# A change to a kernel

A Trainium2 kernel in raw Bass. Each change is traced through the code before it is run; then its result is given, and at the end why.

## The inputs

From the reference program:

~~~python
kernel_name = 'mk_adj_resnorm_d2_adj_64_5a3f1b'
~~~

The reference program's inputs, by name, type and shape:

~~~text
x: float32 [8, 3000, 64]
adj: float32 [8, 3000, 3000]
L0_gnn_kernel: float32 [4, 64, 16]
L0_gnn_attention_kernel: float32 [4, 64, 16]
L0_gnn_attention_kernel_2: float32 [4, 64, 16]
L0_gnn_bias: float32 [1, 1, 4, 16]
L1_gnn_Wm0: float32 [64, 64]
L1_gnn_Ws0: float32 [64, 64]
L1_gnn_b0: float32 [64]
L1_gnn_Wm1: float32 [64, 64]
L1_gnn_Ws1: float32 [64, 64]
L1_gnn_b1: float32 [64]
L1_gnn_Wm2: float32 [64, 64]
L1_gnn_Ws2: float32 [64, 64]
L1_gnn_b2: float32 [64]
~~~

## The kernel

This version passes the check below. Parts that the changes do not touch are left out, as marked.

~~~python
from contextlib import ExitStack
import concourse.bass as bass
from concourse import mybir
F32 = mybir.dt.float32
BF16 = mybir.dt.bfloat16
FP8 = mybir.dt.float8e4
U8 = mybir.dt.uint8
ALU = mybir.AluOpType
ACT = mybir.ActivationFunctionType
AX = mybir.AxisListType
B, N, F = 8, 3000, 64
H, D = 4, 16
HD = H * D
P = 125
T = N // P
CT = 4
C = CT * P
NC = N // C
PIECE = 2 * C
NJ = N // PIECE
BPP = PIECE // P
LAYERS = 3
PAIRS = H // 2
KS = 6 * D
KX = KS + 2
V = D + 1
UNITS = CT * NJ * H
assert UNITS == T * PAIRS == T // 2 * 4
PIECES = CT * NJ
GROUPS = 3
GROUP_UNITS = UNITS // GROUPS
LAG = 5
BIG = 2.0 ** 35
ONE8 = 56.0
EPS = 1e-5
NEG = -3.0e38
PART_S = (0, 0, 1, 1, 0, 2)
PART_O = (0, 1, 0, 1, 2, 0)
# ... lines 39 to 41 left out
        step = (t + 1) * NJ * H + 3
# ... lines 43 to 45 left out
PLAN = turn_plan()
assert PLAN[-1][1:] == ("mask", PIECES - 1, 0)
def back(k, n):
    return k - n if isinstance(k, int) else (k[0], k[1] - n)
def exists(k):
    return not isinstance(k, int) or 0 <= k < NC
def slot(k, n):
    return k % n if isinstance(k, int) else (k[0] + k[1] % n) % n
def upto(b, k, per, i):
    if isinstance(k, int):
        return b * (NC * per) + (k * per + i)
    return (b * NC + k[0]) * per + (k[1] * per + i)
def upto_b(b, k, per, i):
    if isinstance(k, int):
        return (b * NC + k) * per + i
    return (b * NC + k[0]) * per + (k[1] * per + i)
def first_tile(k):
    return k * CT if isinstance(k, int) else k[0] * CT + k[1] * CT
def plan_of(k):
    return [t for t in PLAN if exists(back(k, t[3]))]
def unit_b(k, x):
    c, u = (back(k, 1), x) if x >= 0 else (back(k, 2), x + UNITS)
    return (c, u) if exists(c) else (None, -1)
def build(nc, x, adj, kernel, att1, att2, bias, wm, ws, bb, out):
    scratch = nc.dram_tensor("scratch", (3, 2 * HD, N), BF16, kind="Internal").ap()
    with ExitStack() as ctx:
        def sb(name, shape, dt):
            return ctx.enter_context(nc.sbuf_tensor(name, shape, dt))
        def psum(name, shape, dt):
            return ctx.enter_context(nc.psum_tensor(name, shape, dt))
        def sem(name):
            return ctx.enter_context(nc.semaphore(name))
        AT = sb("AT", [P, T, N], U8)
        MT = sb("MT", [P, 2, T, C], BF16)
        FO = sb("FO", [KX, H, N], BF16)
        FS = sb("FS", [KS, 3, H, C], BF16)
        FQ = sb("FQ", [KX, 2, H, C], BF16)
        A32 = sb("A32", [P, 2, PIECE], F32)
        M16 = sb("M16", [P, 3, PIECE], BF16)
        E = sb("E", [128, 4, PIECE], F32)
        VA = sb("VA", [P, T, H, V], F32)
        OT = sb("OT", [128, 512], F32)
        ON = sb("ON", [P, CT, H, V], F32)
        H0 = sb("H0", [P, T, HD], F32)
# ... lines 90 to 100 left out
        HT = sb("HT", [128, N // 2], F32)
        X = sb("X", [P, T * F], F32)
        WD = sb("WD", [128, 2 * LAYERS, 128], F32)
        bcol = sb("bcol", [128, LAYERS], F32)
        mean = sb("mean", [P, T], F32)
        var = sb("var", [P, T], F32)
        std = sb("std", [P, T], F32)
        rstd = sb("rstd", [P, T], F32)
        work = MT[:, 1, :, :].rearrange("p t c -> p (t c)")
        M3 = work[:, 0:2 * T * 3 * F].rearrange("p (s t a f) -> p s t a f", s=2, a=3, f=F)
        assert 2 * T * 3 * F <= T * C
        REST = OT[0:P, :]
        HALF = T // 2
        X1 = X[:, :].rearrange("p (t f) -> p t f", f=F)
        X1_by_tile = X[:, :].rearrange("p (i h f) -> p h i f", h=2, f=F)
        TMP = H0[:, :, :]
        TMP_by_half = TMP.rearrange("p (h i) f -> p h i f", h=2)
        free = E[:, :, :].rearrange("p s c -> p (s c)")
        at = 0
        xin = free[0:P, at:at + CT * F].rearrange("p (t f) -> p t f", f=F)
        at += CT * F
# ... lines 122 to 127 left out
        WL = MT[0:F, 1, :, :].rearrange("p t c -> p (t c)").bitcast(F32)[:, 0:2 * LAYERS * 2 * F].rearrange(
            "p (m i c) -> p m i c", m=2 * LAYERS, i=2)
        pA = psum("pA", [128, 2, 512], F32)
        pB = psum("pB", [128, 2, 2, 512], F32)
# ... lines 132 to 164 left out
        placed = {"mask": sem("mask_placed"), "shift": sem("shift_placed"), "result": sem("result_placed")}
        at_done = sem("at_done")
        sm_full = sem("sm_full")
# ... lines 168 to 172 left out
        fin = sem("fin")
        x_res = sem("x_res")
        ln1 = sem("ln1")
        ln2 = sem("ln2")
        std_done = sem("std_done")
        x1_done = sem("x1_done")
        xt_full = sem("xt_full")
        ht_done = sem("ht_done")
        mp_full = sem("mp_full")
        m3_high = sem("m3_high")
        m3_rest = sem("m3_rest")
        m3_mid = sem("m3_mid")
        m3_done = sem("m3_done")
        acc_full = sem("acc_full")
        yt_full = sem("yt_full")
        y_done = sem("y_done")
        y_out = sem("y_out")
        passed = sem("passed")
        x_v = x.rearrange("b (t p) f -> b p t f", p=P)
        out_v = out.rearrange("b (t p) f -> b p t f", p=P)
        adj_v = adj.rearrange("b (t p) (j c) -> b t j p c", p=P, c=PIECE)
        scr_v = scratch.rearrange("a p n -> p a n")
        id_p = ident[0:P, 0:P]
        id16 = ident16[0:P, 0:P]
        def banks(ap):
            return ap.rearrange("p (a c) -> p a c", a=2)
        def two_places(k, u):
            return isinstance(k, int) and (k == 0 or k == 1 and u <= LAG)
# ... lines 201 to 209 left out
        PER_CHUNK = {"mask": PIECES, "shift": CT, "result": 1}
        def nth(b, k, kind, i):
            return upto(b, k, PER_CHUNK[kind], i + 1)
        N_CONST = 5
        SLOTS = 3 * T
        GROUP = T // GROUPS
        STEP_FROM = 4 * SLOTS + 36
        STEP_EVERY = 12
        def apart(eng):
            eng.sem_inc(passed, 1)
        block = ctx.enter_context(nc.Block())
        @block.sync
        def _(sp):
# ... lines 223 to 232 left out
            def projections(b, run):
                for c in range(NC):
                    if c >= 1:
                        sp.wait_ge(x_turned, upto(run, c, 1, 0))
                        apart(sp)
                    sp.dma_start(xin, x_v[b, :, CT * c:CT * c + CT, :]).then_inc(x_in, 16)
                    if c >= 1:
                        store_parts(run, c - 1)
                store_parts(run, NC - 1)
# ... lines 242 to 245 left out
            def load_queries(k, slot):
                for g in range(6):
                    sp.dma_start(FS[D * g:D * g + D, slot, :, :],
                                 scratch[PART_S[g], 0:HD, bass.ds(k * C, C)].rearrange(
                                     "(h d) n -> d h n", h=H)).then_inc(fs_in, 16)
            def load_rows(b, run, k):
                for p in range(PIECES):
                    sp.wait_ge(m16_ready, upto(run, k, PIECES, p + 1))
                    apart(sp)
                    sp.dma_start(A32[:, p % 2, :], adj_v[b, first_tile(k) + p // NJ, p % NJ]
                                 ).then_inc(a_in[p % 2], 16)
            def start_graph(b, run):
                projections(b, run)
                sp.wait_ge(scr_out, (run + 1) * (16 * NC))
                apart(sp)
                for g in range(6):
                    sp.dma_start(FO[D * g:D * g + D, :, :],
                                 scratch[PART_O[g], HD:2 * HD, :].rearrange("(h d) n -> d h n", h=H)
                                 ).then_inc(fo_in, 16)
                load_queries(0, 0)
                load_rows(b, run, 0)
            start_graph(0, 0)
            for b in range(B):
                load_queries(1, 1)
                load_rows(b, b, 1)
                load_queries(2, 2)
                with sp.Fori(2, NC - 1) as k:
                    load_rows(b, b, (k, 0))
                    sp.wait_ge(sm_full, upto(b, (k, -1), UNITS, 0))
                    apart(sp)
                    load_queries(k + 1, (k + 1) % 3)
                sp.wait_ge(y_out, (b + 1) * 16)
                apart(sp)
                sp.dma_start(X1, x_v[b]).then_inc(x_res, 16)
                load_rows(b, b, NC - 1)
                sp.wait_ge(sx_full, (b + 1) * (NC * UNITS))
                apart(sp)
                sp.wait_ge(pv_done, (b + 1) * (NC * T))
                apart(sp)
                start_graph((b + 1) % B, b + 1)
        @block.tensor
        def _(pe):
            mm = nc.tensor.matmul
# ... lines 289 to 295 left out
            def turn_x(n):
                pe.wait_ge(x_in, n * 16 + 16)
                apart(pe)
                for t in range(CT):
                    last = nc.tensor.transpose(pX[0:F, P * t:P * t + P], xin[:, t, :], id_p)
                last.then_inc(x_turned, 1)
            def project(n):
                pe.wait_ge(x_sb, n + 1)
                if not (isinstance(n, int) and n == 0):
                    pe.wait_ge(rest_done, n)
                mm(pP[:, 0:C], wqk[:, :], xT, start=True, stop=True).then_inc(proj_full, 1)
            def project_values(n):
                if not (isinstance(n, int) and n == 0):
                    pe.wait_ge(val_done, n)
                for t in range(CT):
                    last = mm(pV[0:P, F * t:F * t + F], xT[:, P * t:P * t + P], wv[:, :],
                              start=True, stop=True)
                last.then_inc(val_full, 1)
            def scores_a(b, k, u):
                t, j, h = u // (NJ * H), u // H % NJ, u % H
                if u == 0:
                    pe.wait_ge(fs_in, upto(b, k, 96, 96))
                if not two_places(k, u):
                    pe.wait_ge(max_done, upto(b, k, UNITS, u + 1))
                elif k == 1 or u >= 2:
                    pe.wait_ge(max_done, upto(b, k, UNITS, u))
                elif u == 0:
                    pe.wait_ge(fo_in, (b + 1) * 96)
                for a in range(2):
                    last = mm(bank_a(k, u)[0:P, a, 0:C], FS[:, slot(k, 3), h, P * t:P * t + P],
                              FO[0:KS, h, PIECE * j + C * a:PIECE * j + C * a + C], start=True, stop=True)
                last.then_inc(sn_full, 1)
# ... lines 328 to 351 left out
            def scores_b(b, k, u):
                i, pair = u // PAIRS, u % PAIRS
                place = place_alone(k, u)
                if place < 2:
                    pe.wait_ge(exp_done, upto_b(b, k, UNITS, u + 1))
                elif place == 2:
                    pe.wait_ge(max_done, upto(b, NC, UNITS, 1))
                else:
                    pe.wait_ge(exp_done, upto_b(b, k, UNITS, u))
                for a in range(2):
                    h = 2 * pair + a
                    last = mm(bank_b(k, u)[0:P, a, 0:C], FO[0:KS, h, P * i:P * i + P], FS[:, slot(k, 3), h, :],
                              start=True, stop=True)
                last.then_inc(sm_full, 1)
            def exponent_b(b, k, u):
# ... lines 367 to 371 left out
                for a in range(2):
                    h = 2 * pair + a
                    last = mm(bank_b(k, u)[0:P, a, 0:C], FO[0:KX, h, P * i:P * i + P], FQ[:, slot(k, 2), h, :],
                              start=False, stop=True, skip_group_check=True)
                last.then_inc(sx_full, 1)
            def values_b(b, k, i):
                pe.wait_ge(exp_done, upto_b(b, k, UNITS, 2 * i + 4))
                if i == 0 and not (isinstance(k, int) and k == 0):
                    pe.wait_ge(ot_done, upto(b, k, 1, 0))
                for h in range(H):
                    last = mm(pO[32 * h:32 * h + V, 0:C], VA[:, i, h, :],
                              E[0:P, (2 * i + h // 2) % 4, C * (h % 2):C * (h % 2) + C],
                              start=(i == 0), stop=(i == T - 1))
                last.then_inc(pv_done, 1)
            def step(b, k, r):
                c, u = unit_b(k, r - LAG - 2)
                if c is not None:
                    exponent_b(b, c, u)
                v, w = unit_b(k, r - LAG - 5)
                values = v is not None and w % 2 == 0
                alone = not exists(k)
                if values and not alone:
                    values_b(b, v, w // 2)
                for n, at in enumerate(plan_of(k)):
                    if at[0] == r:
                        turn(b, k, n)
                if exists(k) and r < UNITS:
                    scores_a(b, k, r)
                c, u = unit_b(k, r - LAG)
                if c is not None:
                    scores_b(b, c, u)
                if values and alone:
                    values_b(b, v, w // 2)
            def body(b, k, steps=UNITS):
                for r in range(steps):
                    step(b, k, r)
            def messages(b, l, j):
                n = b * (LAYERS * GROUPS) + l * GROUPS + j
                pe.wait_ge(ht_done, b * (GROUPS * (LAYERS + 1)) + l * GROUPS + j + 1)
                pe.wait_ge(m3_rest, n)
                apart(pe)
                for i in range(CT):
                    last = mm(pM[0:P, 128 * i:128 * i + 128], HT[:, C * j + P * i:C * j + P * i + P],
                              WD[:, LAYERS + l, :], start=True, stop=True)
                last.then_inc(mp_full, 1)
            def turn_back(b, j):
# ... lines 418 to 420 left out
                else:
                    pe.wait_ge(ln2, b * (8 * GROUPS) + 8 * (j - 1) + 1)
                apart(pe)
                for i in range(CT):
                    last = nc.tensor.transpose(pM[0:P, 128 * i:128 * i + 128], HT[:, C * j + P * i:C * j + P * i + P],
                                               ident[:, :])
                last.then_inc(yt_full, 1)
            def between(b, l, j, s):
                if l == 0:
                    c = b * NC + (NC + 2 * j + s // 36)
                    if s % 36 == 4:
                        turn_x(c)
                    if s % 36 == 14:
                        project(c)
                    if s % 36 == 22:
                        project_values(c)
                    if j == 0 and s in (2, 26):
                        messages(b, 0, 1 + s // 24)
                if j >= 1 and s == 10:
                    if l + 1 < LAYERS:
                        messages(b, l + 1, j - 1)
                    else:
                        turn_back(b, j - 1)
                if j == 0 and l >= 1 and s == 10:
                    messages(b, l, GROUPS - 1)
                at = (l * GROUPS + j) * SLOTS + s - STEP_FROM
                if at >= 0 and at % STEP_EVERY == 0 and at // STEP_EVERY < UNITS // 2:
                    if at == 0:
                        pe.wait_ge(rest_done, b * NC + (NC + NC))
                        pe.wait_ge(val_done, b * NC + (NC + NC))
                    for r in (0, 1):
                        step(b + 1, 0, at // STEP_EVERY * 2 + r)
            def convolutions(b):
                pe.wait_ge(x1_done, b + 1)
                apart(pe)
                pe.wait_ge(at_done, (b + 1) * T)
                apart(pe)
                for j in range(GROUPS):
                    bank = (pA[:, 0, :], pA[:, 1, :], pB[:, 1, 0, :])[j]
                    for i in range(CT):
                        last = nc.tensor.transpose(bank[:, P * i:P * i + P],
                                                   X[:, (CT * j + i) * 2 * F:(CT * j + i + 1) * 2 * F], id_p)
                    last.then_inc(xt_full, 1)
                messages(b, 0, 0)
                for l in range(LAYERS):
                    for j in range(GROUPS):
                        n = b * (LAYERS * GROUPS) + l * GROUPS + j
                        bank = pAcc[:, (l * GROUPS + j) % 2, :]
                        pe.wait_ge(ht_done, b * (GROUPS * (LAYERS + 1)) + l * GROUPS + j + (2 if l or j == 2 else 1))
                        apart(pe)
                        for s in range(SLOTS):
                            between(b, l, j, s)
                            t, a = s // 3, s % 3
                            if j == 0 and s % (3 * GROUP) == 0:
                                pe.wait_ge(m3_done, b * (LAYERS * GROUPS) + l * GROUPS + t // GROUP + 1)
                                apart(pe)
                            tile = t // 2 + HALF * (t % 2)
                            for h in range(2):
                                last = mm(bank[F * h:F * h + F, 0:C], M3[:, l % 2, t, a, :],
                                          AT[:, tile, N // 2 * h + C * j:N // 2 * h + C * j + C].bitcast(FP8),
                                          start=(s == 0), stop=(s == SLOTS - 1), skip_group_check=True)
                            if s == 0:
                                mm(bank[:, 0:C], WD[:, l, :], HT[:, C * j:C * j + C], start=False, stop=False,
                                   skip_group_check=True)
                        last.then_inc(acc_full, 1)
                turn_back(b, GROUPS - 1)
# ... lines 487 to 493 left out
            for b in range(B):
# ... lines 495 to 497 left out
                body(b, NC)
                body(b, NC + 1, LAG + 6)
                convolutions(b)
                pe.wait_ge(ln2, (b + 1) * (8 * GROUPS) - 7)
        @block.vector
        def _(dve):
            v = nc.vector
# ... lines 505 to 514 left out
            def split(n):
                dve.wait_ge(high_done, n + 1)
                if not (isinstance(n, int) and n == 0):
                    dve.wait_ge(parts_done, n)
                v.tensor_tensor(rest, pP[:, 0:C], parts[:, 0, :], ALU.subtract).then_inc(rest_done, 1)
                dve.wait_ge(rest_done, n + 1)
                v.tensor_copy(parts[:, 1, :], rest).then_inc(mid_done, 1)
                dve.wait_ge(mid_done, n + 1)
                v.tensor_tensor(parts[:, 2, :], rest, parts[:, 1, :], ALU.subtract).then_inc(parts_done, 1)
# ... lines 524 to 576 left out
            def step(b, k, r):
                since, t = (r + 1) % (NJ * H), (r + 1) // (NJ * H) - 1
                c = k if t >= 0 else back(k, 1)
                here = exists(c) and r < UNITS
                if exists(k) and r < UNITS:
                    maximum_a(b, k, r)
                if here and since == 2:
                    shift_step(b, c, t % CT, 2)
                c2, u = unit_b(k, r - LAG)
                if c2 is not None:
                    relu_b(b, c2, u)
                if here and since <= 2:
                    shift_step(b, c, t % CT, (0, 1, 3)[since])
                if 0 <= r - LAG - 6 < 5 and exists(back(k, 2)):
                    finish_step(b, back(k, 2), r - LAG - 6)
            def body(b, k, steps=UNITS):
                for r in range(steps):
                    step(b, k, r)
            def layernorm_step(i, xq, q, n, m, sem, other, squares, dst, order, done):
                shape = [P, q.stop - q.start, F]
                def bc(s):
                    return s[:, q].unsqueeze(2).broadcast_to(shape)
                if i == 7:
                    dve.wait_ge(std_done, m)
                elif i > 0:
                    dve.wait_ge(sem, n + i)
                if i == 0:
                    v.tensor_tensor(xq, other, xq, ALU.add).then_inc(sem, 1)
                if i == 1:
                    v.tensor_reduce(mean[:, q], xq, AX.X, ALU.add).then_inc(sem, 1)
                if i == 2:
                    v.tensor_scalar(mean[:, q], mean[:, q], 1.0 / F, None, ALU.mult).then_inc(sem, 1)
                if i == 3:
                    v.tensor_tensor(xq, xq, bc(mean), ALU.subtract).then_inc(sem, 1)
                if i == 4:
                    v.tensor_tensor(squares, xq, xq, ALU.mult).then_inc(sem, 1)
                if i == 5:
                    v.tensor_reduce(var[:, q], squares, AX.X, ALU.add).then_inc(sem, 1)
                if i == 6:
                    v.tensor_scalar(var[:, q], var[:, q], 1.0 / F, EPS, ALU.mult, ALU.add).then_inc(sem, 1)
                if i == 7:
                    v.reciprocal(rstd[:, q], std[:, q]).then_inc(sem, 1)
                if i == 8:
                    v.tensor_tensor(dst, xq.rearrange(order, h=2), bc(rstd).rearrange(order, h=2), ALU.mult).then_inc(done, 1)
            def first_layernorm(b, i):
                layernorm_step(i, H0[:, :, :], slice(0, T), b * 8, b * (GROUPS + 1) + 1, ln1, X1, X1,
                               X1_by_tile, "p (h i) f -> p h i f", x1_done)
            def second_layernorm(b, g, i):
                if i == 0:
                    dve.wait_ge(yt_full, b * GROUPS + g + 1)
                q = slice(g * GROUP, (g + 1) * GROUP)
                layernorm_step(i, X1[:, q, :], q, b * (8 * GROUPS) + 8 * g, b * (GROUPS + 1) + g + 2, ln2,
                               pM[0:P, :].rearrange("p (t f) -> p t f", f=F), REST.rearrange("p (t f) -> p t f", f=F),
                               TMP_by_half[:, :, CT * g:CT * g + CT, :], "p (i h) f -> p h i f", y_done)
            def split_messages(b, l, j):
                n = b * (LAYERS * GROUPS) + l * GROUPS + j + 1
                high, mid, low = (M3[:, l % 2, GROUP * j:GROUP * j + GROUP, a, :] for a in range(3))
                left = REST.rearrange("p (t f) -> p t f", f=F)
                dve.wait_ge(m3_high, n)
                v.tensor_tensor(left, pM[0:P, :].rearrange("p (t f) -> p t f", f=F), high, ALU.subtract
                                ).then_inc(m3_rest, 1)
                dve.wait_ge(m3_rest, n)
                v.tensor_copy(mid, left).then_inc(m3_mid, 1)
                dve.wait_ge(m3_mid, n)
                v.tensor_tensor(low, left, mid, ALU.subtract).then_inc(m3_done, 1)
            def between(b, l, j, s):
                if l == 0:
                    if s % 36 == 22:
                        split(b * NC + (NC + 2 * j + s // 36))
                    if j == 0 and s in (2, 26):
                        split_messages(b, 0, 1 + s // 24)
                if j >= 1 and s == 10 and l + 1 < LAYERS:
                    split_messages(b, l + 1, j - 1)
                if j == 0 and l >= 1 and s == 10:
                    split_messages(b, l, GROUPS - 1)
                at = (l * GROUPS + j) * SLOTS + s - STEP_FROM
                if at >= 0 and at % STEP_EVERY == 0 and at // STEP_EVERY < UNITS // 2:
                    for r in (0, 1):
                        step(b + 1, 0, at // STEP_EVERY * 2 + r)
                if l == LAYERS - 1 and j >= 1 and s % 6 == 0 and s >= 12:
                    i = s // 6 - 2
                    if i <= 6:
                        second_layernorm(b, j - 1, i)
                    elif i - 1 in (7, 8):
                        second_layernorm(b, j - 1, i - 1)
            def convolutions(b):
                split_messages(b, 0, 0)
                for l in range(LAYERS):
                    for j in range(GROUPS):
                        for s in range(SLOTS):
                            between(b, l, j, s)
            for c in range(NC):
                split(c)
            body(0, 0)
            for b in range(B):
                body(b, 1)
                dve.wait_ge(y_out, (b + 1) * 16)
                apart(dve)
                for k in range(2, NC):
                    body(b, k)
                body(b, NC)
                body(b, NC + 1, LAG + 11)
                dve.wait_ge(x_res, (b + 1) * 16)
                dve.wait_ge(fin, (b + 1) * (5 * NC))
                for i in range(9):
                    first_layernorm(b, i)
                convolutions(b)
                for i in range(9):
                    second_layernorm(b, GROUPS - 1, i)
        @block.scalar
        def _(act):
            cp = nc.scalar.copy
            act.wait_ge(consts, N_CONST)
            act.wait_ge(w_turned, 1)
            for i in range(2):
                cp(WD[F * i:F * i + F, :, F * i:F * i + F],
                   pA[F * i:F * i + F, 0, 0:2 * LAYERS * F].rearrange("p (m c) -> p m c", c=F)).then_inc(w_placed, 1)
            def projection(n, tiles):
                act.wait_ge(x_turned, n + 1)
                if not (isinstance(n, int) and n == 0):
                    act.wait_ge(val_full, n)
                cp(xT, pX[0:F, 0:C]).then_inc(x_sb, 1)
                act.wait_ge(proj_full, n + 1)
                if not (isinstance(n, int) and n == 0):
                    act.wait_ge(scr_out, n * 16)
                cp(parts[:, 0, :], pP[:, 0:C]).then_inc(high_done, 1)
                act.wait_ge(val_full, n + 1)
                cp(VA[:, tiles, :, 0:D], pV[0:P, 0:CT * F].rearrange("p (t h d) -> p t h d", t=CT, h=H)
                   ).then_inc(val_done, 1)
# ... lines 706 to 724 left out
            def step(b, k, r):
                for n, at in enumerate(plan_of(k)):
                    if at[0] == r:
                        empty(b, k, n)
                c, u = unit_b(k, r - LAG - 1)
                if c is not None:
                    exp_b(b, c, u)
                if r == LAG + 3 and exists(back(k, 2)):
                    act.wait_ge(pv_done, upto(b, back(k, 1), T, 0))
                    cp(OT[:, 0:C], pO[:, 0:C]).then_inc(ot_done, 1)
            def body(b, k, steps=UNITS):
                for r in range(steps):
                    step(b, k, r)
            def root(sem, n, q):
                act.wait_ge(sem, n)
                nc.scalar.activation(std[:, q], var[:, q], ACT.Sqrt).then_inc(std_done, 1)
            def root2(b, g):
                root(ln2, b * (8 * GROUPS) + 8 * g + 7, slice(g * T // GROUPS, (g + 1) * T // GROUPS))
            def high_part(b, l, j):
                act.wait_ge(mp_full, b * (LAYERS * GROUPS) + l * GROUPS + j + 1)
                cp(M3[:, l % 2, GROUP * j:GROUP * j + GROUP, 0, :], pM[0:P, :].rearrange("p (t f) -> p t f", f=F)
                   ).then_inc(m3_high, 1)
            def between(b, l, j, s):
                if l == 0:
                    c = 2 * j + s // 36
                    if s % 36 == 22:
                        projection(b * NC + (NC + c), slice(CT * c, CT * c + CT))
                    if j == 0 and s in (2, 26):
                        high_part(b, 0, 1 + s // 24)
                if j >= 1 and s == 10 and l + 1 < LAYERS:
                    high_part(b, l + 1, j - 1)
                if j == 0 and l >= 1 and s == 10:
                    high_part(b, l, GROUPS - 1)
                if l == LAYERS - 1 and j >= 1 and s == 50:
                    root2(b, j - 1)
            def convolutions(b):
                for j in range(GROUPS):
                    bank = (pA[:, 0, :], pA[:, 1, :], pB[:, 1, 0, :])[j]
                    act.wait_ge(xt_full, b * GROUPS + j + 1)
                    cp(HT[:, C * j:C * j + C], bank[:, 0:C]).then_inc(ht_done, 1)
                high_part(b, 0, 0)
                for l in range(LAYERS):
                    for j in range(GROUPS):
                        for s in range(SLOTS):
                            between(b, l, j, s)
                            at = (l * GROUPS + j) * SLOTS + s - STEP_FROM
                            if at >= 0 and at % STEP_EVERY == 0 and at // STEP_EVERY < UNITS // 2:
                                for r in (0, 1):
                                    step(b + 1, 0, at // STEP_EVERY * 2 + r)
                        act.wait_ge(acc_full, b * (LAYERS * GROUPS) + l * GROUPS + j + 1)
                        nc.scalar.activation(HT[:, C * j:C * j + C], pAcc[:, (l * GROUPS + j) % 2, 0:C],
                                             ACT.Relu if l < LAYERS - 1 else ACT.Identity,
                                             bias=bcol[:, l:l + 1]).then_inc(ht_done, 1)
            for c in range(NC):
                projection(c, slice(CT * c, CT * c + CT))
            body(0, 0)
            for b in range(B):
                body(b, 1)
                for k in range(2, NC):
                    body(b, k)
                body(b, NC)
                body(b, NC + 1, LAG + 6)
                root(ln1, b * 8 + 7, slice(0, T))
                convolutions(b)
                root2(b, GROUPS - 1)
                act.wait_ge(y_done, (b + 1) * GROUPS)
                apart(act)
                act.dma_start(out_v[b], TMP).then_inc(y_out, 16)
            act.wait_ge(y_out, (B + 1) * 16)
        @block.gpsimd
        def _(pool):
            g = nc.gpsimd
            g.memset(ident[:, :], 0.0).then_inc(ident_step, 1)
            pool.wait_ge(ident_step, 1)
            g.affine_select(out=ident[:, :], in_=ident[:, :], compare_op=ALU.not_equal, fill=1.0, base=0,
                            pattern=[[-1, 128]], channel_multiplier=1).then_inc(ident_step, 1)
            pool.wait_ge(ident_step, 2)
            g.tensor_copy(ident16[:, :], ident[:, :]).then_inc(ident_step, 1)
            def quarter(b, k):
                pool.wait_ge(fs_in, upto(b, k, 96, 96))
                if k >= 2:
                    pool.wait_ge(sx_full, upto(b, back(k, 1), UNITS, 0))
                apart(pool)
                g.tensor_scalar(FQ[0:KS, slot(k, 2), :, :], FS[:, slot(k, 3), :, :], 0.25, 1.0, ALU.mult, ALU.mult
                                ).then_inc(fq_ready, 1)
            def mask(b, k, p):
                pool.wait_ge(a_in[p % 2], upto(b, k, 8 * PIECES, (p // 2 + 1) * 16))
                if p >= 3:
                    pool.wait_ge(max_done, upto(b, k, UNITS, (p - 2) * H + 1))
                    pool.wait_ge(turned["mask"], nth(b, k, "mask", p - 3))
                elif k >= 1:
                    pool.wait_ge(max_done, upto(b, back(k, 1), UNITS, (p - 2 + PIECES) * H + 1))
                    pool.wait_ge(turned["mask"], nth(b, k, "mask", p - 3))
                apart(pool)
                g.tensor_scalar(M16[:, p % 3, :], A32[:, p % 2, :], -1.0, BIG, ALU.add, ALU.mult
                                ).then_inc(m16_ready, 1)
            def adjacency8(b, k, t):
                pool.wait_ge(placed["mask"], nth(b, k, "mask", NJ * t + NJ - 1))
                q = C * k + P * t
                apart(pool)
                g.tensor_scalar(AT[:, :, q:q + P], MT[:, slot(k, 2), :, P * t:P * t + P], ONE8 / BIG, ONE8,
                                ALU.mult, ALU.add).then_inc(at_done, 1)
            def chunk(b, k):
                for p in range(PIECES):
                    if k >= 1 and p % NJ == NJ - 1 and p >= 2 * NJ - 1:
                        adjacency8(b, k, p // NJ - 1)
                    mask(b, k, p)
                    if p == 4:
                        quarter(b, k)
                    if k == 1 and 3 <= p < 3 + CT:
                        if p == 3:
                            pool.wait_ge(y_out, (b + 1) * 16)
                        adjacency8(b, 0, p - 3)
                if k >= 1:
                    adjacency8(b, k, CT - 1)
            chunk(0, 0)
            for b in range(B):
                for k in range(1, NC):
                    chunk(b, k)
                chunk(b + 1, 0)
_INS = ["x", "adj", "L0_gnn_kernel", "L0_gnn_attention_kernel", "L0_gnn_attention_kernel_2", "L0_gnn_bias",
        "L1_gnn_Wm0", "L1_gnn_Ws0", "L1_gnn_b0", "L1_gnn_Wm1", "L1_gnn_Ws1", "L1_gnn_b1",
        "L1_gnn_Wm2", "L1_gnn_Ws2", "L1_gnn_b2"]
def kernel(**inputs):
# ... lines 849 to 853 left out
    for name in _INS:
        a = np.ascontiguousarray(inputs[name])
        arrays[f"in_{name}"] = a
        args[name] = nc.dram_tensor(f"in_{name}", a.shape, mybir.dt.from_np(a.dtype), kind="ExternalInput").ap()
    out = nc.dram_tensor("out_0", (B, N, F), F32, kind="ExternalOutput").ap()
# ... lines 859 to 865 left out
~~~

## The check

Each version is built for the chip and then run in the instruction-level simulator with its race detector on. The run must end, and the outputs must be finite and agree with the reference within bounds. A version can fail by a data race, a semaphore race, a deadlock, NaN or inf, wrong values, a read of memory that it has not written, or a refusal by the build. The simulator fills memory that was never written with NaN and refuses most reads of bytes that still belong to an earlier tile.

## Change 1, to the kernel above

~~~diff
--- before.py
+++ after.py
@@ -109,12 +109,15 @@
         work = MT[:, 1, :, :].rearrange("p t c -> p (t c)")
         M3 = work[:, 0:2 * T * 3 * F].rearrange("p (s t a f) -> p s t a f", s=2, a=3, f=F)
         assert 2 * T * 3 * F <= T * C
+        SQUARES = MT[:, 0, :, :].rearrange("p t c -> p (t c)").bitcast(F32)[:, 0:CT * F].rearrange(
+            "p (t f) -> p t f", f=F)
         REST = OT[0:P, :]
         HALF = T // 2
         X1 = X[:, :].rearrange("p (t f) -> p t f", f=F)
         X1_by_tile = X[:, :].rearrange("p (i h f) -> p h i f", h=2, f=F)
         TMP = H0[:, :, :]
         TMP_by_half = TMP.rearrange("p (h i) f -> p h i f", h=2)
+        H0_by_half = H0[:, :, :].rearrange("p (h i) f -> p h i f", h=2)
         free = E[:, :, :].rearrange("p s c -> p (s c)")
         at = 0
         xin = free[0:P, at:at + CT * F].rearrange("p (t f) -> p t f", f=F)
@@ -173,6 +176,7 @@
         fin = sem("fin")
         x_res = sem("x_res")
         ln1 = sem("ln1")
+        rstd_done = sem("rstd_done")
         ln2 = sem("ln2")
         std_done = sem("std_done")
         x1_done = sem("x1_done")
@@ -250,10 +254,16 @@
                                      "(h d) n -> d h n", h=H)).then_inc(fs_in, 16)
             def load_rows(b, run, k):
                 for p in range(PIECES):
+                    if k == 1 and p == 3 and b >= 1:
+                        store_result(b - 1)
                     sp.wait_ge(m16_ready, upto(run, k, PIECES, p + 1))
                     apart(sp)
                     sp.dma_start(A32[:, p % 2, :], adj_v[b, first_tile(k) + p // NJ, p % NJ]
                                  ).then_inc(a_in[p % 2], 16)
+            def store_result(b):
+                sp.wait_ge(y_done, (b + 1) * GROUPS)
+                apart(sp)
+                sp.dma_start(out_v[b], TMP).then_inc(y_out, 16)
             def start_graph(b, run):
                 projections(b, run)
                 sp.wait_ge(scr_out, (run + 1) * (16 * NC))
@@ -269,20 +279,24 @@
                 load_queries(1, 1)
                 load_rows(b, b, 1)
                 load_queries(2, 2)
-                with sp.Fori(2, NC - 1) as k:
-                    load_rows(b, b, (k, 0))
-                    sp.wait_ge(sm_full, upto(b, (k, -1), UNITS, 0))
+                for k in range(2, NC - 1):
+                    load_rows(b, b, k)
+                    sp.wait_ge(sm_full, upto(b, k - 1, UNITS, 0))
                     apart(sp)
                     load_queries(k + 1, (k + 1) % 3)
                 sp.wait_ge(y_out, (b + 1) * 16)
                 apart(sp)
-                sp.dma_start(X1, x_v[b]).then_inc(x_res, 16)
+                for h in range(2):
+                    sp.dma_start(X1_by_tile[:, h, :, :], x_v[b, :, HALF * h:HALF * h + HALF, :]).then_inc(x_res, 16)
                 load_rows(b, b, NC - 1)
                 sp.wait_ge(sx_full, (b + 1) * (NC * UNITS))
                 apart(sp)
                 sp.wait_ge(pv_done, (b + 1) * (NC * T))
                 apart(sp)
-                start_graph((b + 1) % B, b + 1)
+                if b + 1 < B:
+                    start_graph(b + 1, b + 1)
+            store_result(B - 1)
+            sp.wait_ge(y_out, (B + 1) * 16)
         @block.tensor
         def _(pe):
             mm = nc.tensor.matmul
@@ -376,8 +390,10 @@
                 last.then_inc(sx_full, 1)
             def values_b(b, k, i):
                 pe.wait_ge(exp_done, upto_b(b, k, UNITS, 2 * i + 4))
-                if i == 0 and not (isinstance(k, int) and k == 0):
+                if i == 0 and k >= 1:
                     pe.wait_ge(ot_done, upto(b, k, 1, 0))
+                if i == 0 and k == 0 and b >= 1:
+                    pe.wait_ge(ln2, b * (8 * GROUPS) - 7)
                 for h in range(H):
                     last = mm(pO[32 * h:32 * h + V, 0:C], VA[:, i, h, :],
                               E[0:P, (2 * i + h // 2) % 4, C * (h % 2):C * (h % 2) + C],
@@ -390,13 +406,13 @@
                 v, w = unit_b(k, r - LAG - 5)
                 values = v is not None and w % 2 == 0
                 alone = not exists(k)
+                if exists(k) and r < UNITS:
+                    scores_a(b, k, r)
                 if values and not alone:
                     values_b(b, v, w // 2)
                 for n, at in enumerate(plan_of(k)):
                     if at[0] == r:
                         turn(b, k, n)
-                if exists(k) and r < UNITS:
-                    scores_a(b, k, r)
                 c, u = unit_b(k, r - LAG)
                 if c is not None:
                     scores_b(b, c, u)
@@ -426,7 +442,7 @@
                                                ident[:, :])
                 last.then_inc(yt_full, 1)
             def between(b, l, j, s):
-                if l == 0:
+                if l == 0 and b + 1 < B:
                     c = b * NC + (NC + 2 * j + s // 36)
                     if s % 36 == 4:
                         turn_x(c)
@@ -434,8 +450,13 @@
                         project(c)
                     if s % 36 == 22:
                         project_values(c)
-                    if j == 0 and s in (2, 26):
-                        messages(b, 0, 1 + s // 24)
+                if l == 0 and j == 0:
+                    if s == 2:
+                        messages(b, 0, 1)
+                    if s == 24:
+                        turn_nodes(b, 2)
+                    if s == 36:
+                        messages(b, 0, 2)
                 if j >= 1 and s == 10:
                     if l + 1 < LAYERS:
                         messages(b, l + 1, j - 1)
@@ -444,23 +465,27 @@
                 if j == 0 and l >= 1 and s == 10:
                     messages(b, l, GROUPS - 1)
                 at = (l * GROUPS + j) * SLOTS + s - STEP_FROM
-                if at >= 0 and at % STEP_EVERY == 0 and at // STEP_EVERY < UNITS // 2:
+                if b + 1 < B and at >= 0 and at % STEP_EVERY == 0 and at // STEP_EVERY < UNITS // 2:
                     if at == 0:
                         pe.wait_ge(rest_done, b * NC + (NC + NC))
                         pe.wait_ge(val_done, b * NC + (NC + NC))
                     for r in (0, 1):
                         step(b + 1, 0, at // STEP_EVERY * 2 + r)
+            def turn_nodes(b, j):
+                pe.wait_ge(x1_done, b * (GROUPS + 1) + (j + 1 if j < 2 else GROUPS + 1))
+                apart(pe)
+                bank = (pA[:, 0, :], pA[:, 1, :], pB[:, 1, 0, :])[j]
+                for i in range(CT):
+                    last = nc.tensor.transpose(bank[:, P * i:P * i + P],
+                                               X[:, (CT * j + i) * 2 * F:(CT * j + i + 1) * 2 * F], id_p)
+                last.then_inc(xt_full, 1)
             def convolutions(b):
-                pe.wait_ge(x1_done, b + 1)
-                apart(pe)
                 pe.wait_ge(at_done, (b + 1) * T)
                 apart(pe)
-                for j in range(GROUPS):
-                    bank = (pA[:, 0, :], pA[:, 1, :], pB[:, 1, 0, :])[j]
-                    for i in range(CT):
-                        last = nc.tensor.transpose(bank[:, P * i:P * i + P],
-                                                   X[:, (CT * j + i) * 2 * F:(CT * j + i + 1) * 2 * F], id_p)
-                    last.then_inc(xt_full, 1)
+                turn_nodes(b, 0)
+                turn_nodes(b, 1)
+                pe.wait_ge(placed["result"], nth(b, NC - 1, "result", 0))
+                apart(pe)
                 messages(b, 0, 0)
                 for l in range(LAYERS):
                     for j in range(GROUPS):
@@ -498,7 +523,6 @@
                 body(b, NC)
                 body(b, NC + 1, LAG + 6)
                 convolutions(b)
-                pe.wait_ge(ln2, (b + 1) * (8 * GROUPS) - 7)
         @block.vector
         def _(dve):
             v = nc.vector
@@ -618,14 +642,53 @@
                     v.reciprocal(rstd[:, q], std[:, q]).then_inc(sem, 1)
                 if i == 8:
                     v.tensor_tensor(dst, xq.rearrange(order, h=2), bc(rstd).rearrange(order, h=2), ALU.mult).then_inc(done, 1)
-            def first_layernorm(b, i):
-                layernorm_step(i, H0[:, :, :], slice(0, T), b * 8, b * (GROUPS + 1) + 1, ln1, X1, X1,
-                               X1_by_tile, "p (h i) f -> p h i f", x1_done)
+            def center_nodes(b, c, i):
+                half, at = c // GROUPS, CT * (c % GROUPS)
+                q = slice(CT * c, CT * c + CT)
+                xq = H0[:, q, :]
+                if i == 0:
+                    if c == 0:
+                        dve.wait_ge(x_res, (b + 1) * 32)
+                    dve.wait_ge(fin, (b * NC + c + 1) * 5)
+                else:
+                    dve.wait_ge(ln1, (b * NC + c) * 7 + i)
+                if i == 0:
+                    v.tensor_tensor(xq, X1_by_tile[:, half, at:at + CT, :], xq, ALU.add).then_inc(ln1, 1)
+                if i == 1:
+                    v.tensor_reduce(mean[:, q], xq, AX.X, ALU.add).then_inc(ln1, 1)
+                if i == 2:
+                    v.tensor_scalar(mean[:, q], mean[:, q], 1.0 / F, None, ALU.mult).then_inc(ln1, 1)
+                if i == 3:
+                    v.tensor_tensor(xq, xq, mean[:, q].unsqueeze(2).broadcast_to([P, CT, F]), ALU.subtract
+                                    ).then_inc(ln1, 1)
+                if i == 4:
+                    if c == 0:
+                        dve.wait_ge(at_done, b * T + (NC - 1) * CT)
+                    v.tensor_tensor(SQUARES, xq, xq, ALU.mult).then_inc(ln1, 1)
+                if i == 5:
+                    v.tensor_reduce(var[:, q], SQUARES, AX.X, ALU.add).then_inc(ln1, 1)
+                if i == 6:
+                    v.tensor_scalar(var[:, q], var[:, q], 1.0 / F, EPS, ALU.mult, ALU.add).then_inc(ln1, 1)
+            def invert_std(b, late):
+                dve.wait_ge(std_done, b * (GROUPS + 2) + late + 1)
+                q = slice(CT * (NC - 1), T) if late else slice(0, CT * (NC - 1))
+                v.reciprocal(rstd[:, q], std[:, q]).then_inc(rstd_done, 1)
+            def scale_nodes(b, c, both):
+                half, at = c // GROUPS, CT * (c % GROUPS)
+                dve.wait_ge(rstd_done, b * 2 + (2 if c == NC - 1 else 1))
+                if both:
+                    scale = rstd[:, :].rearrange("p (h i) -> p h i", h=2)[:, :, at:at + CT]
+                    v.tensor_tensor(X1_by_tile[:, :, at:at + CT, :], H0_by_half[:, :, at:at + CT, :],
+                                    scale.unsqueeze(3).broadcast_to([P, 2, CT, F]), ALU.mult).then_inc(x1_done, 1)
+                else:
+                    q = slice(CT * c, CT * c + CT)
+                    v.tensor_tensor(X1_by_tile[:, half, at:at + CT, :], H0[:, q, :],
+                                    rstd[:, q].unsqueeze(2).broadcast_to([P, CT, F]), ALU.mult).then_inc(x1_done, 1)
             def second_layernorm(b, g, i):
                 if i == 0:
                     dve.wait_ge(yt_full, b * GROUPS + g + 1)
                 q = slice(g * GROUP, (g + 1) * GROUP)
-                layernorm_step(i, X1[:, q, :], q, b * (8 * GROUPS) + 8 * g, b * (GROUPS + 1) + g + 2, ln2,
+                layernorm_step(i, X1[:, q, :], q, b * (8 * GROUPS) + 8 * g, b * (GROUPS + 2) + g + 3, ln2,
                                pM[0:P, :].rearrange("p (t f) -> p t f", f=F), REST.rearrange("p (t f) -> p t f", f=F),
                                TMP_by_half[:, :, CT * g:CT * g + CT, :], "p (i h) f -> p h i f", y_done)
             def split_messages(b, l, j):
@@ -641,16 +704,18 @@
                 v.tensor_tensor(low, left, mid, ALU.subtract).then_inc(m3_done, 1)
             def between(b, l, j, s):
                 if l == 0:
-                    if s % 36 == 22:
+                    if s % 36 == 22 and b + 1 < B:
                         split(b * NC + (NC + 2 * j + s // 36))
-                    if j == 0 and s in (2, 26):
-                        split_messages(b, 0, 1 + s // 24)
+                    if j == 0 and s == 2:
+                        split_messages(b, 0, 1)
+                    if j == 0 and s == 36:
+                        split_messages(b, 0, 2)
                 if j >= 1 and s == 10 and l + 1 < LAYERS:
                     split_messages(b, l + 1, j - 1)
                 if j == 0 and l >= 1 and s == 10:
                     split_messages(b, l, GROUPS - 1)
                 at = (l * GROUPS + j) * SLOTS + s - STEP_FROM
-                if at >= 0 and at % STEP_EVERY == 0 and at // STEP_EVERY < UNITS // 2:
+                if b + 1 < B and at >= 0 and at % STEP_EVERY == 0 and at // STEP_EVERY < UNITS // 2:
                     for r in (0, 1):
                         step(b + 1, 0, at // STEP_EVERY * 2 + r)
                 if l == LAYERS - 1 and j >= 1 and s % 6 == 0 and s >= 12:
@@ -660,7 +725,6 @@
                     elif i - 1 in (7, 8):
                         second_layernorm(b, j - 1, i - 1)
             def convolutions(b):
-                split_messages(b, 0, 0)
                 for l in range(LAYERS):
                     for j in range(GROUPS):
                         for s in range(SLOTS):
@@ -669,20 +733,35 @@
                 split(c)
             body(0, 0)
             for b in range(B):
-                body(b, 1)
+                for r in range(UNITS):
+                    step(b, 1, r)
+                    if b >= 1 and r <= 5:
+                        for i in ((0, 1), (2, 3), (4, 5), (6,), (7,), (8,))[r]:
+                            second_layernorm(b - 1, GROUPS - 1, i)
                 dve.wait_ge(y_out, (b + 1) * 16)
                 apart(dve)
                 for k in range(2, NC):
                     body(b, k)
-                body(b, NC)
-                body(b, NC + 1, LAG + 11)
-                dve.wait_ge(x_res, (b + 1) * 16)
-                dve.wait_ge(fin, (b + 1) * (5 * NC))
-                for i in range(9):
-                    first_layernorm(b, i)
+                for r in range(UNITS):
+                    step(b, NC, r)
+                    i = r - LAG - 1
+                    if 0 <= i < 7 * (NC - 1):
+                        center_nodes(b, i // 7, i % 7)
+                for r in range(LAG + 6):
+                    step(b, NC + 1, r)
+                invert_std(b, 0)
+                for c in range(GROUPS):
+                    scale_nodes(b, c, c < GROUPS - 1)
+                for r in range(LAG + 6, LAG + 11):
+                    step(b, NC + 1, r)
+                for i in range(7):
+                    center_nodes(b, NC - 1, i)
+                split_messages(b, 0, 0)
+                invert_std(b, 1)
+                scale_nodes(b, NC - 1, False)
                 convolutions(b)
-                for i in range(9):
-                    second_layernorm(b, GROUPS - 1, i)
+            for i in range(9):
+                second_layernorm(B - 1, GROUPS - 1, i)
         @block.scalar
         def _(act):
             cp = nc.scalar.copy
@@ -738,8 +817,15 @@
             def root(sem, n, q):
                 act.wait_ge(sem, n)
                 nc.scalar.activation(std[:, q], var[:, q], ACT.Sqrt).then_inc(std_done, 1)
+            def root1(b, late):
+                root(ln1, (b * NC + (NC if late else NC - 1)) * 7,
+                     slice(CT * (NC - 1), T) if late else slice(0, CT * (NC - 1)))
             def root2(b, g):
                 root(ln2, b * (8 * GROUPS) + 8 * g + 7, slice(g * T // GROUPS, (g + 1) * T // GROUPS))
+            def copy_nodes(b, j):
+                bank = (pA[:, 0, :], pA[:, 1, :], pB[:, 1, 0, :])[j]
+                act.wait_ge(xt_full, b * GROUPS + j + 1)
+                cp(HT[:, C * j:C * j + C], bank[:, 0:C]).then_inc(ht_done, 1)
             def high_part(b, l, j):
                 act.wait_ge(mp_full, b * (LAYERS * GROUPS) + l * GROUPS + j + 1)
                 cp(M3[:, l % 2, GROUP * j:GROUP * j + GROUP, 0, :], pM[0:P, :].rearrange("p (t f) -> p t f", f=F)
@@ -747,10 +833,14 @@
             def between(b, l, j, s):
                 if l == 0:
                     c = 2 * j + s // 36
-                    if s % 36 == 22:
+                    if s % 36 == 22 and b + 1 < B:
                         projection(b * NC + (NC + c), slice(CT * c, CT * c + CT))
-                    if j == 0 and s in (2, 26):
-                        high_part(b, 0, 1 + s // 24)
+                    if j == 0 and s == 2:
+                        high_part(b, 0, 1)
+                    if j == 0 and s == 24:
+                        copy_nodes(b, 2)
+                    if j == 0 and s == 36:
+                        high_part(b, 0, 2)
                 if j >= 1 and s == 10 and l + 1 < LAYERS:
                     high_part(b, l + 1, j - 1)
                 if j == 0 and l >= 1 and s == 10:
@@ -758,17 +848,16 @@
                 if l == LAYERS - 1 and j >= 1 and s == 50:
                     root2(b, j - 1)
             def convolutions(b):
-                for j in range(GROUPS):
-                    bank = (pA[:, 0, :], pA[:, 1, :], pB[:, 1, 0, :])[j]
-                    act.wait_ge(xt_full, b * GROUPS + j + 1)
-                    cp(HT[:, C * j:C * j + C], bank[:, 0:C]).then_inc(ht_done, 1)
+                copy_nodes(b, 0)
+                copy_nodes(b, 1)
                 high_part(b, 0, 0)
+                root1(b, 1)
                 for l in range(LAYERS):
                     for j in range(GROUPS):
                         for s in range(SLOTS):
                             between(b, l, j, s)
                             at = (l * GROUPS + j) * SLOTS + s - STEP_FROM
-                            if at >= 0 and at % STEP_EVERY == 0 and at // STEP_EVERY < UNITS // 2:
+                            if b + 1 < B and at >= 0 and at % STEP_EVERY == 0 and at // STEP_EVERY < UNITS // 2:
                                 for r in (0, 1):
                                     step(b + 1, 0, at // STEP_EVERY * 2 + r)
                         act.wait_ge(acc_full, b * (LAYERS * GROUPS) + l * GROUPS + j + 1)
@@ -779,18 +868,18 @@
                 projection(c, slice(CT * c, CT * c + CT))
             body(0, 0)
             for b in range(B):
-                body(b, 1)
-                for k in range(2, NC):
+                for r in range(UNITS):
+                    if b >= 1 and r == 4:
+                        root2(b - 1, GROUPS - 1)
+                    step(b, 1, r)
+                for k in range(2, NC + 1):
                     body(b, k)
-                body(b, NC)
-                body(b, NC + 1, LAG + 6)
-                root(ln1, b * 8 + 7, slice(0, T))
+                for r in range(LAG + 6):
+                    if r == LAG + 1:
+                        root1(b, 0)
+                    step(b, NC + 1, r)
                 convolutions(b)
-                root2(b, GROUPS - 1)
-                act.wait_ge(y_done, (b + 1) * GROUPS)
-                apart(act)
-                act.dma_start(out_v[b], TMP).then_inc(y_out, 16)
-            act.wait_ge(y_out, (B + 1) * 16)
+            root2(B - 1, GROUPS - 1)
         @block.gpsimd
         def _(pool):
             g = nc.gpsimd
@@ -832,8 +921,8 @@
                     if p == 4:
                         quarter(b, k)
                     if k == 1 and 3 <= p < 3 + CT:
-                        if p == 3:
-                            pool.wait_ge(y_out, (b + 1) * 16)
+                        if p == 3 and b >= 1:
+                            pool.wait_ge(acc_full, b * (LAYERS * GROUPS))
                         adjacency8(b, 0, p - 3)
                 if k >= 1:
                     adjacency8(b, k, CT - 1)
@@ -841,7 +930,8 @@
             for b in range(B):
                 for k in range(1, NC):
                     chunk(b, k)
-                chunk(b + 1, 0)
+                if b + 1 < B:
+                    chunk(b + 1, 0)
 _INS = ["x", "adj", "L0_gnn_kernel", "L0_gnn_attention_kernel", "L0_gnn_attention_kernel_2", "L0_gnn_bias",
         "L1_gnn_Wm0", "L1_gnn_Ws0", "L1_gnn_b0", "L1_gnn_Wm1", "L1_gnn_Ws1", "L1_gnn_b1",
         "L1_gnn_Wm2", "L1_gnn_Ws2", "L1_gnn_b2"]
~~~

### Trace

1. The diff in order.
 - Views: `SQUARES` on 1 KiB of `MT[:,0]`, and `H0_by_half`. New semaphore `rstd_done`.
 - SP: the result store moves from ACT to piece 3 of chunk 1 of the next graph. `Fori` becomes a Python loop, X loads as two DMAs, the wrap-around `start_graph` goes, and a final store and wait are added.
 - PE: `values_b` has new waits, `scores_a` moves ahead in `step`, `turn_nodes` is split out (j=2 at slot 24, its messages at slot 36), and the closing `ln2` wait goes.
 - DVE: first layer norm per chunk (`center_nodes`, `invert_std`, `scale_nodes`). The last second layer norm moves into body(b,1).
 - ACT: `root1`, `copy_nodes`, a moved `root2`. Pool: `acc_full` replaces `y_out`. Work for graph B is guarded off.

2. Constants: T=24, NC=6, CT=4, NJ=3, PIECES=12, UNITS=48, HALF=12, GROUP=8, SLOTS=72, LAG=5.

3. Store and `y_out`. The old code waited for 16 at b=0 and (B+1)*16 at the end, so 16 come from an unprinted line; the new code adds 16 per graph, eight in all, and ends at 144. Can the store deadlock? It blocks SP before piece 3 of chunk 1 until `y_done` reaches 3b. DVE gives that at r=5 of body(b,1), where maximum units 0 to 5 use pieces 0 and 1. Piece 3 is first scored at u=12. No cycle appears there. TMP is H0, next written by chunk 0's finish in body(b,2), behind DVE's wait on `y_out`.

4. X load. `X1_by_tile[:, h, :, :]` is [125,12,64], matching `x_v[b,:,12h:12h+12,:]`. Two DMAs give 32, and `(b + 1) * 32` needs both in full. X's earlier reader, the deferred norm, ends before `y_done`, the store and SP's `y_out` wait. For c=4, half=1 and at=4 give tile 16, equal to q's start.

5. `center_nodes`. `fin` for chunk c needs (6b+c+1)*5. Chunk 4 finishes at r=11..15 of body(b,6), and its i=0 sits at r=6+28=34. The last step is r=40, inside 48. `ln1` counts 7 per chunk: c=1, i=1 waits for 42b+8, one step after its add. Chunk 5 runs after finish steps at r=11..15 of the tail. Each producer precedes its wait.

6. Does `SQUARES` overwrite a live mask? It covers 512 bf16 of slot 0, tile 0 and a little of tile 1, which last held chunk 4. The first write is at r=10 of body(b,6), after `at_done >= 24b+20`, which is Pool's last read of chunk 4. DVE's relu for chunk 4 ends at r=4. The next mask in slot 0 belongs to chunk 0 of b+1, emptied by ACT after `root1(b, 1)`, whose `ln1` wait covers the last read. `relu_b` and `exponent_b` are partly left out, so any PE read of MT cannot be checked.

7. Deviations. `std_done` is five per graph: root1 twice, root2 three times. `second_layernorm` waits 5b+g+3, correct for g=0 (third) and g=2 (fifth). `rstd_done` is 2b+1 and 2b+2. `x1_done` is four per graph: chunks 0 and 3, 1 and 4, 2, then 5. `turn_nodes` waits 4b+1, 4b+2 and 4b+4, each covering both halves of its columns. DVE reads std after ACT's completion, and ACT rewrites it only after later `ln1` or `ln2` counts, so nothing crosses.

8. Does the late norm lock against the first messages? PE turns nodes 0 and 1, ACT copies them, PE issues messages 0, ACT writes high and then runs `root1(b, 1)`. DVE finishes chunk 5's centering, splits, then inverts. Each wait points backwards. PE at slot 24 waits for `x1_done` 4, which DVE reaches before `between`. Slot 48 needs `m3_done` 3, from the messages at slot 36. `ht_done` for j=1 is 2, and for j=2 it is 4: three copies and one activation. The chain closes.

9. Deferred norm. `yt_full` is raised by PE before body(b,1); i=0..6 run at r=0..3. ACT's `root2` stands before its step 4 and waits for 24(b-1)+23; DVE's i=7 at r=4 then gets its root. Is pM overwritten early? The first `values_b(b,0,0)` is at r=10 and waits for 24b-7, the count after i=0, the pM read. Is REST, which is OT, overwritten early? ACT copies to OT at r=8 of body(b,2), after its own root2 wait for i=6, hence after i=5 read REST.

10. Accumulator turnover. At k=0 the `ot_done` wait is gone for b>=1. The previous copy is older on ACT than `copy_nodes`, and its `ht_done` is waited for by messages, so `pO` is free. `k >= 1` needs an integer; the PE loop is partly left out, though DVE and ACT use integer loops.

11. Is pA free for `turn_nodes(0)`? Its last exps are covered by `values_b(b,5,23)`, which waits 2*23+4=50, and DVE's reads by `x1_done`. OT and result: PE waits `placed["result"]` for 6(b+1) before messages, so the split cannot overwrite OT while it is turned.

12. Bank `pB[:, 1, 0, :]` at slot 24 lies two slots behind `project_values` at 22. If pV or pP shared it, ACT's or DVE's evacuation could collide; the Trainium skill's PSUM page says two engines in one bank and quadrant are not arbitrated. The aliases of pX, pP and pV are left out. On the exit side, messages at slot 36 wait for `ht_done` 3 before `turn_x` at slot 40, so the copied bank is released. The entry side stays unproved, not shown faulty.

13. `scores_a` first: it depends on `max_done` of earlier units, and the DVE steps behind that need PE work of earlier steps only. Shift turns come at step +3, while shift steps use since 0..2, so no same-step need shows; `turn_plan` is partly left out.

14. Pool: `acc_full` 9b means every AT-reading matmul of graph b-1 has completed, since the increment rides on the last matmul; the Trainium skill's tensor engine page has matmuls complete in program order. At b=0 AT has no earlier graph's reader. Guards on graph B match on PE, DVE, ACT, Pool and SP: projection, split, step and chunk are all absent for b=7.

15. Legality: `scale` becomes [125,2,4,64], one partition and three free dims, all in SBUF. The bitcast copies the form of `WL`. MT grows by nothing.

16. Forecast: no printed fault. The riskiest new access is `SQUARES` over MT slot 0, closed by `dve.wait_ge(at_done, b * T + (NC - 1) * CT)` and DVE's own `ln1` waits. The residual risk is the unseen bank aliasing at slot 24, which would be a data race. A pass is expected.

Verdict before the run: it passes the check (chance of passing: 71 in 100).

### Result

The version failed with a data race.

~~~text
RaceCondition: Single-core race (core 0)
WRITE(OT) without proper synchronization with prior op READ(OT) which is DVE instruction #8843, but this WRITE is only synchronized with DVE instructions through #8842.
Prior Instruction I-62537 : DVE TensorTensor wait:S[m3_mid]>=67 out=[dt.bfloat16@MT_set+16736:[[24000, 125], [192, 8], [1, 64]]] in=[dt.float32@OT_set:[[512, 125], [1, 512]], dt.bfloat16@MT_set+16672:[[24000, 125], [192, 8], [1, 64]]] op=AluOpType.subtract  update:S[m3_done]++1
Current Instruction I-62539 : DVE TensorTensor wait:S[m3_high]>=68 out=[dt.float32@OT_set:[[512, 125], [1, 512]]] in=[dt.float32@pO_set:[[512, 125], [1, 512]], dt.bfloat16@MT_set+18144:[[24000, 125], [192, 8], [1, 64]]] op=AluOpType.subtract  update:S[m3_rest]++1
~~~

## Trying a fix

The prior DVE instruction is `low` of message 67 (graph 7, layer 1, group 0): it reads OT through `left` and raises `m3_done`. The current one, of message 68, rewrites OT after `m3_high` 68. ACT's `high_part` follows PE's `messages`, which needs `m3_rest` 67, raised before `low`. PE asks for `m3_done` 67 only at layer 1, slot 0, after message 68. For b<7, DVE's waits in `split` or `step` on its own later operations ordered this; the added `b + 1 < B` guards remove them. From the printed waits, 68 to 69, 70 to 71 and 71 to 72 have the same gap. The repair must order each OT rewrite after the previous `low`. One wait in `split_messages` covers every pair and keeps the guards.

~~~diff
--- before.py
+++ after.py
@@ -696,4 +696,5 @@
                 high, mid, low = (M3[:, l % 2, GROUP * j:GROUP * j + GROUP, a, :] for a in range(3))
                 left = REST.rearrange("p (t f) -> p t f", f=F)
+                dve.wait_ge(m3_done, n - 1)
                 dve.wait_ge(m3_high, n)
                 v.tensor_tensor(left, pM[0:P, :].rearrange("p (t f) -> p t f", f=F), high, ALU.subtract
~~~

`m3_done` rises once per split, so n - 1 is exactly the previous split's `low`, earlier on DVE; for the first split it is 0. The added wait therefore orders OT's reader before its rewriter and cannot deadlock. The later `second_layernorm` reaches REST only after its `ln2` chain. The remaining risk is another ordering that graph 7 lost with the guarded work, or a fault in left-out lines; the printed waits show none. Chance of passing: 88 in 100.

The patched version passed the check.

The run confirms that the added `m3_done` wait removes the race and that no further fault shows in the simulator; the patched version was not run on a chip. It cures the fault. The counted increment is DVE's own and earlier, so every guard and the rest of the change stay. The pairs named beyond the reported one were recounted, not run separately. For the reported pair the lost order came from waits in `split`, which are printed. For 70 to 71 and 71 to 72 it would have come from `step`, and the waits in the functions that it calls lie in left-out lines, so that part is inferred. Where order already existed, the wait is redundant.

## Why change 1 failed

The deciding rule comes from the message: a DVE write must be ordered after the prior DVE read of the same bytes, and program order alone is not accepted. Before the change, a wait in the work for the next graph, which was then done after graph 7 too, lay between the two calls. It counted an increment of a later DVE instruction and so ordered `low`.

The Trainium skill's pages state that VectorE's queue is strict FIFO and that a same-engine read after a write, with no semaphore between, was measured stale. The pair here is a write after a read, and the runs shown do not tell whether a chip would give wrong values.

The trace in hindsight. Step 14 stopped short. It found, truly, the graph-B guards matching across engines, "projection, split, step and chunk are all absent for b=7". It did not ask what the removed work ordered on DVE.

Recounting b=7 also shows which pairs stayed ordered: in layer 0, n=65, n=66 and n=67 follow PE's `m3_done` waits for 64, 65 and 66 at slots 0, 24 and 48, and n=70 follows the wait for 69 at slot 48 of layer 1.

Steps 9 and 11 followed OT through the deferred norm and the turn of the result, and step 12 followed the slot-24 bank, but no step took two successive `split_messages` calls as a pair on REST. The slot-24 bank doubt of step 12 did not appear in the message, and the patched version passes with that access kept. Step 16's "no printed fault" was false, since the fault lies in printed lines.

Step 10 also misread the diff, without bearing on the result. For the integer k = 0 the old `values_b` line already skipped the `ot_done` wait, so no wait is gone there and the change only adds the one on `ln2`.

To carry over. When work is guarded off for the last iteration, check which of the remaining accesses, those of one engine to the same bytes included, were ordered only by the removed work's semaphore waits, and recount that iteration alone.
